# A change to a kernel

A Trainium2 kernel in raw Bass. Each change is traced through the code before it is run; then its result is given, and at the end why.

## The inputs

From the reference program:

~~~python
kernel_name = 'mk_gnn_resnorm_d2_gnn_r32_b40e53'
~~~

The reference program's inputs, by name, type and shape:

~~~text
x: float32 [1250, 512]
src: int32 [20000]
dst: int32 [20000]
edge_attr_32: float32 [20000, 32]
edge_attr_4: float32 [20000, 4]
L0_gnn_W: float32 [512, 512]
L0_gnn_b: float32 [512]
L0_gnn_a: float32 [1024, 1]
L1_gnn_W_pre0: float32 [128, 128]
L1_gnn_b_pre0: float32 [128]
L1_gnn_W_pre1: float32 [128, 128]
L1_gnn_W_nd0: float32 [128, 128]
L1_gnn_b_nd0: float32 [128]
L1_gnn_W_nd1: float32 [128, 128]
L1_gnn_W_g1: float32 [256, 256]
L1_gnn_b_g1: float32 [256]
L1_gnn_W_g2: float32 [256, 256]
L1_gnn_b_g2: float32 [256]
L1_gnn_W_f1: float32 [32, 32]
L1_gnn_W_f2: float32 [32, 512]
L1_gnn_W_s1: float32 [384, 32]
L1_gnn_W_s2: float32 [32, 512]
L1_gnn_W_o0: float32 [128, 128]
L1_gnn_b_o0: float32 [128]
L1_gnn_W_o1: float32 [128, 128]
~~~

## The kernel

This version passes the check below. Parts that the changes do not touch are left out, as marked.

~~~python
import numpy as np
import concourse.bass as bass
from concourse import mybir
from contextlib import ExitStack
F32 = mybir.dt.float32
F32R = mybir.dt.float32r
I32 = mybir.dt.int32
BF16 = mybir.dt.bfloat16
ALU = mybir.AluOpType
ACT = mybir.ActivationFunctionType
AX = mybir.AxisListType
N, D, E = 1250, 512, 20000
MUL, HID, EA, SH = 128, 32, 32, 4
P = 128
NB = -(-N // P)
NPAD = NB * P
LASTN = N - (NB - 1) * P
EP = 125
EC = E // EP
GE = 2 * P
NG = (E + NB * (GE - 1)) // GE
NT = 2 * NG
assert NG % 4 == 0
ROW = EA + SH + 2
IL, JD = EA + SH, EA + SH + 1
XT = D + 2
TC, ONE = D, D + 1
TW = D + 3 * MUL
R = 4
SLOPE = 0.1
EPS = 1e-5
NS = 4
def build(nc, x, src, dst, edge_rows, W, b, a, W_pre0, b_pre0, W_pre1, W_nd0, b_nd0, W_nd1, W_g1, b_g1,
          W_g2, b_g2, W_f1, W_f2, W_s1, W_s2, W_o0, b_o0, W_o1, out):
    ctx = ExitStack()
    with ctx:
        def sb(name, shape, dt=F32, scope=ctx):
            return scope.enter_context(nc.sbuf_tensor(name, shape, dt))
        def sem(name):
            return ctx.enter_context(nc.semaphore(name))
        slots_d = nc.dram_tensor("slots_d", [P * NT, ROW], F32, kind="Internal").ap()
        xt_d = nc.dram_tensor("xt_d", [NPAD, XT], F32, kind="Internal").ap()
        tab_d = nc.dram_tensor("tab_d", [NPAD, TW], F32, kind="Internal").ap()
        ident = sb("ident", [P, P])
# ... lines 45 to 47 left out
        iota = sb("iota", [P, P])
# ... lines 49 to 77 left out
        xj = ring[:, :].rearrange("p (r k w) -> p r k w", r=R, k=2)
        ed = sb("ed", [P, R, 2, ROW])
# ... lines 80 to 119 left out
        ps = ctx.enter_context(nc.psum_tensor("ps", [P, 8, 512], F32))
# ... lines 121 to 137 left out
        vn = [0]
        def link(eng, ins):
            vn[0] += 1
            ins.then_inc(vc, 1)
            eng.wait_ge(vc, vn[0])
        with nc.Block() as block:
            loads = [0]
            @block.sync
            def _(sp):
                sp.dma_start(si[:, 0, :], src.rearrange("(p c) -> p c", p=EP)).then_inc(in_e, 16)
                sp.dma_start(si[:, 1, :], dst.rearrange("(p c) -> p c", p=EP)).then_inc(in_e, 16)
                sp.wait_ge(consts, 1)
                sp.dma_start(xt[:, 0:NB - 1, 0:D], x[0:(NB - 1) * P, :].rearrange("(b p) n -> p b n", p=P)).then_inc(in_x, 16)
                sp.dma_start(xt[0:LASTN, NB - 1, 0:D], x[(NB - 1) * P:N, :]).then_inc(in_x, 16)
                sp.dma_start(er, edge_rows.rearrange("(p c) w -> p c w", p=EP)).then_inc(in_er, 16)
                sp.wait_ge(fill_ready, 1)
                sd = slots_d.rearrange("(p t) w -> p t w", p=P)
                for c in range(NT // 22):
                    sp.dma_start(sd[:, 22 * c:22 * c + 22, :], fill[:, :, :]).then_inc(filled, 16)
                sp.wait_ge(filled, 16 * (NT // 22))
                sp.wait_ge(xt_ready, 1)
                sp.dma_start(xt_d.rearrange("(b p) n -> p b n", p=P), xt[:, :, :]).then_inc(xt_out, 16)
                sp.wait_ge(xt_out, 16)
            @block.scalar
            def _(act):
                def load(dst_, src_):
                    loads[0] += 1
                    act.dma_start(dst_, src_).then_inc(in_w, 16)
                load(W_sb[:, :, :], W.rearrange("(c p) n -> p c n", p=P))
                load(a_bc[:, :, :].rearrange("p c n -> p (c n)"), a.rearrange("n o -> (o n)").partition_broadcast(P))
                load(b_bc[:, :], b.partition_broadcast(P))
                load(bnd_bc[:, :], b_nd0.partition_broadcast(P))
                load(bo_bc[:, :], b_o0.partition_broadcast(P))
                load(bpre[:, :], b_pre0.rearrange("(p o) -> p o", o=1))
                for c in range(2):
                    load(bg1[:, c:c + 1], b_g1[P * c:P * c + P].rearrange("(p o) -> p o", o=1))
                    load(bg2[:, c:c + 1], b_g2[P * c:P * c + P].rearrange("(p o) -> p o", o=1))
                for d_, s_ in ((wpre0, W_pre0), (wpre1, W_pre1), (wnd0, W_nd0), (wnd1, W_nd1), (wo0, W_o0), (wo1, W_o1), (wf1, W_f1)):
                    load(d_[:, :], s_)
                load(wg1[:, :, :], W_g1.rearrange("(c p) n -> p c n", p=P))
                load(wg2[:, :, :], W_g2.rearrange("(c p) n -> p c n", p=P))
                load(ws1[:, :, :], W_s1.rearrange("(c p) n -> p c n", p=P))
                for q in range(4):
                    load(wfull[32 * q:32 * q + 32, 0, :], W_s2)
                    load(wfull[32 * q:32 * q + 32, 1, :], W_f2)
                act.wait_ge(in_w, 16 * loads[0])
                act.wait_ge(wabc_ready, 1)
                act.activation(wa_bc[:, :, :], ps[:, 0:2, :], ACT.Copy).then_inc(wabc_ready, 1)
                act.wait_ge(sbc_ready, 1)
                act.activation(s_bc[:, :, :].rearrange("p b n -> p (b n)"),
                               ps[:, 2:5, :].rearrange("p b n -> p (b n)")[:, 0:NB * P], ACT.Copy).then_inc(sbc_ready, 1)
            NLOADS = 28
            @block.gpsimd
            def _(g):
                g.memset(xt[:, NB - 1, :], 0.0).then_inc(consts, 1)
                g.iota(iota_i[:, :], [[1, P]], base=0, channel_multiplier=0).then_inc(pool_c, 1)
                g.memset(ident[:, :], 0.0).then_inc(pool_c, 1)
                g.memset(ones[:, :], 1.0).then_inc(pool_c, 1)
                g.memset(fill[:, :, :], 0.0).then_inc(pool_c, 1)
                g.wait_ge(pool_c, 4)
                g.tensor_copy(iota[:, :], iota_i[:, :]).then_inc(pool_c, 1)
                g.affine_select(out=ident[:, :], in_=ident[:, :], compare_op=ALU.not_equal, fill=1.0, base=0,
                                pattern=[[-1, P]], channel_multiplier=1).then_inc(pool_c, 1)
                g.affine_select(out=below[:, :], in_=ones[:, :], compare_op=ALU.is_gt, fill=0.0, base=0,
                                pattern=[[1, P]], channel_multiplier=-1).then_inc(pool_c, 1)
                g.memset(fill[:, :, IL], -1.0).then_inc(fill_ready, 1)
                g.memset(odd32[:, :], 0.0).then_inc(pool_c, 1)
                g.memset(upper[:, :], 0.0).then_inc(pool_c, 1)
                g.memset(half[:, :], 0.5).then_inc(pool_c, 1)
                g.memset(epsc[:, :], EPS).then_inc(pool_c, 1)
                g.memset(ones10[:, :], 1.0).then_inc(pool_c, 1)
                g.memset(acc[:, :, :], 0.0).then_inc(pool_c, 1)
                g.wait_ge(pool_c, 13)
                g.affine_select(out=acc[:, NB - 1, D:D + 1], in_=acc[:, NB - 1, D:D + 1], compare_op=ALU.is_gt, fill=1.0,
                                base=LASTN, pattern=[[0, 1]], channel_multiplier=-1).then_inc(pool_c, 1)
# ... lines 213 to 288 left out
            def _(pe):
                pe.wait_ge(pool_c, 14)
                pe.wait_ge(rowtot_ready, 1)
                pe.matmul(ps[:, 5, 0:NB], ones[0:EP, :], rowtot[:, :], start=True, stop=True)
                pe.matmul(ps[0:EP, 6, 0:NB], below[0:EP, 0:EP], rowtot[:, :], start=True, stop=True).then_inc(base_ready, 1)
                pe.wait_ge(wa_ready, 1)
                for h in range(2):
                    for c in range(4):
                        mm = pe.matmul(ps[:, h, P * c:P * c + P], wa[:, c, h:h + 1].to_broadcast([P, P]), ident[:, :],
                                       start=True, stop=True)
                mm.then_inc(wabc_ready, 1)
                pe.wait_ge(score_ready, 1)
                for q in range(NB):
                    mm = pe.matmul(ps[:, 2 + q // 4, P * (q % 4):P * (q % 4) + P],
                                   score[:, 0, q:q + 1].to_broadcast([P, P]), ident[:, :], start=True, stop=True)
                mm.then_inc(sbc_ready, 1)
# ... lines 305 to 308 left out
        with nc.Block() as block:
            @block.vector
            def _(v):
                def batch(c, h, guard):
                    if guard is not None:
                        v.wait_ge(scattered[h], guard)
                    v.tensor_scalar(stage[:, h, :, :].bitcast(I32), er[:, bass.ds(c, NS), :].bitcast(I32), 0, None, ALU.bitwise_or)
                    v.tensor_copy(stage_pos[:, h, :], rowpos[:, bass.ds(c, NS)]).then_inc(staged, 1)
                batch(0, 0, None)
                batch(NS, 1, None)
                with v.Fori(1, EC // (2 * NS)) as i:
                    for h in range(2):
                        batch(i * (2 * NS) + h * NS, h, i * (16 * NS))
            @block.gpsimd
            def _(g):
                with g.Fori(0, EC // (2 * NS)) as i:
                    for h in range(2):
                        g.wait_ge(staged, i * 2 + (h + 1))
                        g.sem_inc(issue, 1)
                        for k in range(NS):
                            g.indirect_dma_start(slots_d[:, :], bass.IndirectOffsetOnAxis(ap=stage_pos[:, h, k:k + 1], axis=0),
                                                 stage[:, h, k, :], None).then_inc(scattered[h], 16)
                for h in range(2):
                    g.wait_ge(scattered[h], 16 * NS * (EC // (2 * NS)))
# ... lines 333 to 349 left out
        acc_done = sem("acc_done")
        issue1 = sem("issue1")
        def pipelined(eng, *stages):
            for i in range(2 * R):
                for lag, step in stages:
                    if i >= lag:
                        step(i - lag, (i - lag) % R, (i - lag) // R + 1)
            with eng.Fori(0, (NG - 2 * R) // R) as j:
                for c in range(R):
                    for lag, step in stages:
                        g0 = 2 * R + c - lag
                        step(j * R + g0, g0 % R, j + (g0 // R + 1))
            for i in range(NG, NG + max(lag for lag, _ in stages)):
                for lag, step in stages:
                    if i - lag < NG:
                        step(i - lag, (i - lag) % R, (i - lag) // R + 1)
        def first(g, m):
            return isinstance(g, int) and g < m
        with nc.Block() as block:
            @block.sync
            def _(sp):
                def load(g, r, n):
                    if not first(g, R):
                        sp.wait_ge(a_done, g - (R - 1))
                    sp.dma_start(ed[:, r, :, :], sd2[:, bass.ds(g * 2, 2), :]).then_inc(ed_in[r], 16)
                pipelined(sp, (0, load))
            @block.gpsimd
            def _(gp):
                def gather(g, r, n):
                    if not first(g, R):
                        gp.wait_ge(row_done, g - (R - 1))
                        gp.sem_inc(issue1, 1)
                    gp.wait_ge(ed_in[r], n * 16)
                    gp.sem_inc(issue1, 1)
                    for k in range(2):
                        gp.indirect_dma_start(xg[:, r, k, :], None, xt_d[:, :],
                                              bass.IndirectOffsetOnAxis(ap=ed[:, r, k, JD:JD + 1].bitcast(I32), axis=0))\
                          .then_inc(xg_in[r], 16)
                pipelined(gp, (0, gather))
            @block.vector
            def _(v):
                def early(g, r, n):
                    blk_r = v.value_load(gblk[0:1, bass.ds(g, 1)], min_val=0, max_val=NB - 1)
                    v.wait_ge(ed_in[r], n * 16)
                    for k in range(2):
                        ins = v.scalar_tensor_tensor(junk2[:, k, :], iota[:, :], ed[:, r, k, IL:IL + 1],
                                                     s_bc[:, bass.ds(blk_r, 1), :].rearrange("p b n -> p (b n)"),
                                                     ALU.is_equal, ALU.mult, accum_out=sv[:, r, k:k + 1])
                    ins.then_inc(s_done, 1)
                    v.wait_ge(s_done, g + 1)
                    v.wait_ge(xg_in[r], n * 32)
                    v.tensor_tensor(z[:, r, :], sv[:, r, :], xg[:, r, :, TC], ALU.add).then_inc(z_done, 1)
                    v.wait_ge(z_done, g + 1)
                    v.scalar_tensor_tensor(zl[:, r, :], z[:, r, :], SLOPE, z[:, r, :], ALU.mult, ALU.max).then_inc(zl_done, 1)
                def late(g, r, n):
                    v.wait_ge(e_done, g + 1)
                    for k in range(2):
                        ins = v.tensor_scalar(aw[:, r, k, :], iota[:, :], ed[:, r, k, IL:IL + 1], ev[:, r, k:k + 1],
                                              ALU.is_equal, ALU.mult)
                    ins.then_inc(a_done, 1)
                def later(g, r, n):
                    blk_r = v.value_load(gblk[0:1, bass.ds(g, 1)], min_val=0, max_val=NB - 1)
                    v.wait_ge(row_done, g + 1)
                    u = r % 2
                    if not first(g, 1):
                        v.wait_ge(acc_done, g)
                    dst_ = acc[:, bass.ds(blk_r, 1), :].rearrange("p b n -> p (b n)")
                    v.tensor_tensor(dst_, dst_, ps[:, 2 * u:2 * u + 2, :].rearrange("p b n -> p (b n)")[:, 0:D + 1],
                                    ALU.add).then_inc(acc_done, 1)
                pipelined(v, (0, early), (1, late), (2, later))
            @block.scalar
            def _(act):
                def body(g, r, n):
                    act.wait_ge(zl_done, g + 1)
                    act.activation(ev[:, r, :], zl[:, r, :], ACT.Exp).then_inc(e_done, 1)
                pipelined(act, (0, body))
            @block.tensor
            def _(pe):
                def body(g, r, n):
                    u = r % 2
                    pe.wait_ge(a_done, g + 1)
                    if not first(g, 2):
                        pe.wait_ge(acc_done, g - 1)
                    for k in range(2):
                        pe.matmul(ps[:, 2 * u, :], aw[:, r, k, :], xg[:, r, k, 0:D], start=(k == 0), stop=(k == 1))
                        mm = pe.matmul(ps[:, 2 * u + 1, 0:1], aw[:, r, k, :], xg[:, r, k, ONE:ONE + 1],
                                       start=(k == 0), stop=(k == 1))
                    mm.then_inc(row_done, 1)
                pipelined(pe, (0, body))
# ... lines 439 to 464 left out
        VN, AN, PN = 20, 9, 8
        def pair_psum(k0, n):
            return ps[:, k0:k0 + n, :]
        with nc.Block() as block:
            @block.vector
            def _(v):
                link(v, v.tensor_tensor(xt[:, :, 0:D], xt[:, :, 0:D], b_bc[:, :].unsqueeze(1).to_broadcast([P, NB, D]), ALU.add))
                with v.Fori(0, NB // 2) as q:
                    vb = q * VN
                    step = [0]
                    def done(ins):
                        step[0] += 1
                        ins.then_inc(q_v, 1)
                    def own():
                        v.wait_ge(q_v, vb + step[0])
                    two = bass.ds(q * 2, 2)
                    done(v.tensor_scalar(rcp[:, :], acc[:, two, D], 1.0, None, ALU.mult))
# ... lines 482 to 610 left out
            def _(sp):
                with sp.Fori(0, NB // 2) as q:
                    sp.wait_ge(q_v, q * VN + 19)
                    sp.dma_start(tab_d[bass.ds(q * GE, GE), :].rearrange("(k p) w -> p k w", p=P), tabrow[:, :, :]).then_inc(tab_out, 16)
                sp.wait_ge(tab_out, 16 * (NB // 2))
            @block.gpsimd
            def _(gp):
                gp.wait_ge(tab_out, 16 * (NB // 2))
                gp.memset(acc[:, :, :], 0.0)
        nodes.close()
        sweep2 = ExitStack()
        oh = sb("oh", [P, R, 2, P], scope=sweep2)
        shr = sb("shr", [P, R, 2, SH], scope=sweep2)
        ohT = sb("ohT", [P, 2, GE], F32R, scope=sweep2)
        eaT = sb("eaT", [HID, 2, GE], scope=sweep2)
        P0c = sb("P0c", [P, 2, P], scope=sweep2)
        prod = sb("prod", [P, 2, 3 * MUL], scope=sweep2)
        ipT = sb("ipT", [P, GE], scope=sweep2)
        lx = sb("lx", [P, 512], scope=sweep2)
        sp_ = sb("sp_", [P, 512], scope=sweep2)
        sph = sb("sph", [P, 512], F32R, scope=sweep2)
        hcomb = sb("hcomb", [P, 2, 512], F32R, scope=sweep2)
        S_sb = sb("S_sb", [P, 2, D], scope=sweep2)
        wv = sb("wv", [P, 2, D], scope=sweep2)
        t1 = sb("t1", [P, 2, P], scope=sweep2)
        dd = sb("dd", [P, 3, 2, P], scope=sweep2)
        bb = sb("bb", [P, 2, P], scope=sweep2)
        cc = sb("cc", [P, 2, 3 * P], scope=sweep2)
        msg = W_sb[:, :, :].rearrange("p (u k) n -> p u k n", u=2)
        ed2 = [sem(f"ed2_{r}") for r in range(R)]
        xj_in = [sem(f"xj_in{r}") for r in range(R)]
        issue2 = sem("issue2")
        oh_ready = sem("oh_ready")
        tr_ready = sem("tr_ready")
# ... lines 645 to 660 left out
        f_ready = sem("f_ready")
        w_done = sem("w_done")
        c_done = sem("c_done")
        lv = sem("lv")
        msg_ready = sem("msg_ready")
        sum_ready = sem("sum_ready")
        acc2_done = sem("acc2_done")
        LV = 4
        psT, psH, psS, psF, psA = ps[:, 0, :], ps[:, 3, :], ps[:, 4, :], ps[:, 5:7, :], ps[:, 7, :]
        def after(eng, s_, count):
            if not (isinstance(count, int) and count <= 0):
                eng.wait_ge(s_, count)
        with nc.Block() as block:
            @block.sync
            def _(sp):
                def load(g, r, n):
                    if not first(g, R):
                        sp.wait_ge(prod_ready, g - (R - 1))
                    sp.dma_start(ed[:, r, :, :], sd2[:, bass.ds(g * 2, 2), :]).then_inc(ed2[r], 16)
                pipelined(sp, (0, load))
            @block.gpsimd
            def _(gp):
                def gather(g, r, n):
                    if not first(g, R):
                        gp.wait_ge(msg_ready, g - (R - 1))
                        gp.sem_inc(issue2, 1)
                    gp.wait_ge(ed2[r], n * 16)
                    gp.sem_inc(issue2, 1)
                    for k in range(2):
                        gp.indirect_dma_start(xj[:, r, k, :], None, tab_d[:, :],
                                              bass.IndirectOffsetOnAxis(ap=ed[:, r, k, JD:JD + 1].bitcast(I32), axis=0))\
                          .then_inc(xj_in[r], 16)
                def vectors(g, r, n):
                    gp.wait_ge(w_done, g + 1)
                    for k in range(2):
                        ins = gp.tensor_tensor(cc[:, k, :].rearrange("p (m n) -> p m n", m=3),
                                               xj[:, r, k, P:D].rearrange("p (m n) -> p m n", m=3),
                                               wv[:, k, P:2 * P].unsqueeze(1).to_broadcast([P, 3, P]), ALU.mult)
                    ins.then_inc(c_done, 1)
                pipelined(gp, (0, gather), (3, vectors))
            @block.tensor
            def _(pe):
                def turn_rows(g, r, n):
                    pe.wait_ge(oh_ready, g + 1)
                    after(pe, ipT_ready, g)
                    after(pe, eaT_ready, g)
                    for k in range(2):
                        pe.transpose(psT[:, P * k:P * k + P], oh[:, r, k, :], ident[:, :])
                    for k in range(2):
                        mm = pe.transpose(psT[0:EA, GE + P * k:GE + P * k + P], ed[:, r, k, 0:EA], ident[:, :])
                    mm.then_inc(tr_ready, 1)
                def sources(g, r, n):
                    u = r % 2
                    blk_r = pe.value_load(gblk[0:1, bass.ds(g, 1)], min_val=0, max_val=NB - 1)
                    pe.wait_ge(ohT_ready, g + 1)
                    after(pe, prod_ready, g)
                    for k in range(2):
                        for part, tab in enumerate((p1h, p1l)):
                            mm = pe.matmul(ps[:, 1 + k, 0:3 * MUL], ohT[:, u, P * k:P * k + P],
                                           tab[:, bass.ds(blk_r, 1), :].rearrange("p b n -> p (b n)"),
                                           start=(part == 0), stop=(part == 1))
                    mm.then_inc(pi_ready, 1)
                def inner(g, r, n):
                    pe.wait_ge(prod_ready, g + 1)
                    pe.wait_ge(eaT_ready, g + 1)
                    for k in range(2):
                        for c in range(3):
                            mm = pe.matmul(psT[:, P * k:P * k + P], prod[:, k, P * c:P * c + P], ident[:, :], is_transpose=True,
                                           start=(c == 0), stop=(c == 2))
                    mm.then_inc(ip_ready, 1)
                def hidden(g, r, n):
                    u = r % 2
                    pe.wait_ge(ipT_ready, g + 1)
                    pe.wait_ge(p0c_ready, g + 1)
                    after(pe, sp_done, g)
                    pe.matmul(psH[:, 0:GE], ws1c[:, :, :].rearrange("p q h -> p (q h)"), ipT[:, :], start=True, stop=False)
                    pe.matmul(psH[:, 0:GE], P0c[:, u, :], ohT[:, u, :].bitcast(F32), start=False, stop=True)
                    pe.matmul(psH[:, GE:512], wf1r[:, :, :].rearrange("p q h -> p (q h)"), eaT[:, u, :],
                              start=True, stop=True).then_inc(hid_ready, 1)
                def factors0(g, r, n):
                    u = r % 2
                    pe.wait_ge(comb_ready, g + 1)
                    after(pe, s_copied, g * 2)
                    pe.matmul(psS, hcomb[:, u, 0:P], wstack[:, 0, :], start=True, stop=True).then_inc(s_ready, 1)
                    after(pe, w_done, g)
                    for k in range(2):
                        mm = pe.matmul(psF[:, k, :], hcomb[:, u, GE + P * k:GE + P * k + P], wstack[:, 1, :], start=True, stop=True)
                    mm.then_inc(f_ready, 1)
                def factors1(g, r, n):
                    u = r % 2
                    pe.wait_ge(s_copied, g * 2 + 1)
                    pe.matmul(psS, hcomb[:, u, P:GE], wstack[:, 0, :], start=True, stop=True).then_inc(s_ready, 1)
                def sums(g, r, n):
                    u = r % 2
                    pe.wait_ge(msg_ready, g + 1)
                    after(pe, acc2_done, g)
                    for k in range(2):
                        mm = pe.matmul(psA, oh[:, r, k, :], msg[:, u, k, :], start=(k == 0), stop=(k == 1))
                    mm.then_inc(sum_ready, 1)
                pipelined(pe, (3, factors0), (1, inner), (3, factors1), (4, sums), (0, turn_rows), (1, hidden), (0, sources))
            @block.scalar
            def _(act):
                def factor_out(g, r, n):
                    for k in range(2):
                        act.wait_ge(s_ready, g * 2 + (k + 1))
                        if k == 0:
                            after(act, w_done, g)
                        act.activation(S_sb[:, k, 0:GE], psS[:, 0:GE], ACT.Copy, scale=shr[:, r, k, 0:1])
                        act.activation(S_sb[:, k, GE:512], psS[:, GE:512], ACT.Copy).then_inc(s_copied, 1)
                def inner_out(g, r, n):
                    act.wait_ge(ip_ready, g + 1)
                    after(act, hid_ready, g)
                    act.activation(ipT[:, :], psT[:, 0:GE], ACT.Copy).then_inc(ipT_ready, 1)
                def rows_out(g, r, n):
                    u = r % 2
                    act.wait_ge(tr_ready, g + 1)
                    after(act, hid_ready, g - 1)
                    act.activation(ohT[:, u, :], psT[:, 0:GE], ACT.Copy).then_inc(ohT_ready, 1)
                    act.activation(eaT[:, u, :], psT[0:EA, GE:512], ACT.Copy).then_inc(eaT_ready, 1)
                def node_part(g, r, n):
                    u = r % 2
                    blk_r = act.value_load(gblk[0:1, bass.ds(g, 1)], min_val=0, max_val=NB - 1)
                    act.activation(P0c[:, u, :], P0[:, bass.ds(blk_r, 1), :].rearrange("p b n -> p (b n)"), ACT.Copy).then_inc(p0c_ready, 1)
                def log_part(g, r, n):
                    act.wait_ge(hid_ready, g + 1)
                    after(act, sp_done, g)
                    act.activation(lx[:, :], psH, ACT.Abs).then_inc(abs_done, 1)
                    act.wait_ge(abs_done, g + 1)
                    act.activation(lx[:, :], lx[:, :], ACT.Exp, scale=-1.0).then_inc(exp_done, 1)
                    act.wait_ge(exp_done, g + 1)
                    act.activation(lx[:, :], lx[:, :], ACT.Ln, scale=0.5, bias=half[:, 0:1]).then_inc(ln_done, 1)
                def high_part(g, r, n):
                    act.wait_ge(sp_done, g + 1)
                    after(act, comb_ready, g)
                    act.activation(sph[:, :], sp_[:, :], ACT.Copy, scale=odd32[:, 0:1]).then_inc(sph_done, 1)
                act.preload_act_table_set("natural_log_exp_and_others")
                pipelined(act, (3, factor_out), (1, inner_out), (2, high_part), (0, node_part), (0, rows_out), (1, log_part))
            @block.vector
            def _(v):
                def sh(r, k, m):
                    return shr[:, r, k, m:m + 1]
                def one_hot(g, r, n):
                    v.wait_ge(ed2[r], n * 16)
                    after(v, sum_ready, g - (R - 1))
                    v.tensor_copy(shr[:, r, :, :], ed[:, r, :, EA:EA + SH])
                    for k in range(2):
                        ins = v.tensor_scalar(oh[:, r, k, :], iota[:, :], ed[:, r, k, IL:IL + 1], None, ALU.is_equal)
                    ins.then_inc(oh_ready, 1)
                def products(g, r, n):
                    v.wait_ge(xj_in[r], n * 32)
                    v.wait_ge(pi_ready, g + 1)
                    after(v, ip_ready, g)
                    v.tensor_tensor(prod[:, :, :], ps[:, 1:3, 0:3 * MUL], xj[:, r, :, D:TW], ALU.mult).then_inc(prod_ready, 1)
                def split(g, r, n):
                    u = r % 2
                    v.wait_ge(sph_done, g + 1)
                    after(v, f_ready, g - 1)
                    after(v, s_ready, g * 2 - 2)
                    v.tensor_tensor(hcomb[:, u, :], sp_[:, :], sph[:, :].bitcast(F32), ALU.subtract).then_inc(comb_ready, 1)
                def softplus(g, r, n):
                    v.wait_ge(ln_done, g + 1)
                    after(v, comb_ready, g)
                    v.scalar_tensor_tensor(sp_[:, :], psH, 0.0, lx[:, :], ALU.max, ALU.add).then_inc(sp_done, 1)
                def messages(g, r, n):
                    u = r % 2
                    v.wait_ge(f_ready, g + 1)
                    v.wait_ge(s_copied, g * 2 + 2)
                    after(v, c_done, g)
                    v.tensor_tensor(wv[:, :, :], S_sb[:, :, :], psF, ALU.mult).then_inc(w_done, 1)
                    after(v, sum_ready, g - 1)
                    after(v, msg_ready, g)
                    lb = g * LV
                    for k in range(2):
                        v.tensor_scalar(dd[:, 0, k, :], xj[:, r, k, P:2 * P], sh(r, k, 1), None, ALU.mult)
                    v.wait_ge(w_done, g + 1)
                    v.tensor_tensor(bb[:, :, :], wv[:, :, GE:3 * P], xj[:, r, :, 0:P], ALU.mult).then_inc(lv, 1)
                    v.tensor_tensor(t1[:, :, :], wv[:, :, 0:P], xj[:, r, :, 0:P], ALU.mult)
                    v.wait_ge(lv, lb + 1)
                    for k in range(2):
                        ins = v.scalar_tensor_tensor(dd[:, 1, k, :], xj[:, r, k, 2 * P:3 * P], sh(r, k, 2), dd[:, 0, k, :], ALU.mult, ALU.add)
                    ins.then_inc(lv, 1)
                    v.wait_ge(lv, lb + 2)
                    for k in range(2):
                        ins = v.scalar_tensor_tensor(dd[:, 2, k, :], xj[:, r, k, 3 * P:D], sh(r, k, 3), dd[:, 1, k, :], ALU.mult, ALU.add)
                    ins.then_inc(lv, 1)
                    v.wait_ge(lv, lb + 3)
                    v.scalar_tensor_tensor(dd[:, 0, :, :], dd[:, 2, :, :], 1.0 / 3.0 ** 0.5, wv[:, :, 3 * P:D], ALU.mult, ALU.mult).then_inc(lv, 1)
                    v.wait_ge(lv, lb + 4)
                    v.tensor_tensor(msg[:, u, :, 0:P], t1[:, :, :], dd[:, 0, :, :], ALU.add)
                    v.wait_ge(c_done, g + 1)
                    for m in range(3):
                        for k in range(2):
                            ins = v.scalar_tensor_tensor(msg[:, u, k, P * (m + 1):P * (m + 2)], bb[:, k, :], sh(r, k, m + 1),
                                                         cc[:, k, P * m:P * m + P], ALU.mult, ALU.add)
                    ins.then_inc(msg_ready, 1)
                def accumulate(g, r, n):
                    blk_r = v.value_load(gblk[0:1, bass.ds(g, 1)], min_val=0, max_val=NB - 1)
                    v.wait_ge(sum_ready, g + 1)
                    after(v, acc2_done, g)
                    dst_ = acc[:, bass.ds(blk_r, 1), 0:D].rearrange("p b n -> p (b n)")
                    v.tensor_tensor(dst_, dst_, psA, ALU.add).then_inc(acc2_done, 1)
                pipelined(v, (1, products), (0, one_hot), (2, split), (3, messages), (1, softplus), (4, accumulate))
        sweep2.close()
# ... lines 864 to 876 left out
        FV = 8
        with nc.Block() as block:
            @block.vector
            def _(v):
                with v.Fori(0, NB // 2) as q:
# ... lines 882 to 886 left out
                    def own():
                        v.wait_ge(f_v, fb + step[0])
                    two = bass.ds(q * 2, 2)
                    done(v.tensor_tensor(ya[:, :, :], acc[:, two, 0:D], selfx[:, two, :], ALU.add))
# ... lines 891 to 920 left out
            def _(act):
                with act.Fori(0, NB // 2) as q:
                    act.wait_ge(f_p, q * 2 + 1)
                    act.activation(yT[:, :, :], pair_psum(0, 2), ACT.Copy).then_inc(f_a, 1)
                    act.wait_ge(f_v, q * FV + 5)
                    act.activation(sd_[:, :], mv[:, :, 1], ACT.Sqrt, bias=epsc[:, 0:1]).then_inc(f_a, 1)
            @block.tensor
            def _(pe):
                with pe.Fori(0, NB // 2) as q:
                    pe.wait_ge(f_v, q * FV + 1)
                    for k in range(2):
                        for c in range(4):
                            mm = pe.transpose(ps[:, k, P * c:P * c + P], ya[:, k, P * c:P * c + P], ident[:, :])
                    mm.then_inc(f_p, 1)
                    pe.wait_ge(f_a, q * 2 + 1)
                    for k in range(2):
                        for c in range(4):
                            mm = pe.matmul(ps[:, 2 + k, P * c:P * c + P], yT[:, k, P * c:P * c + P],
                                           (wo1 if c else wo0)[:, :], start=True, stop=True)
                    mm.then_inc(f_p, 1)
            @block.sync
            def _(sp):
                with sp.Fori(0, NB // 2) as q:
                    sp.wait_ge(f_v, q * FV + 7)
                    sp.dma_start(out[bass.ds(q * GE, GE), :].rearrange("(k p) w -> p k w", p=P), x1c[:, :, :]).then_inc(out_done, 16)
                sp.wait_ge(out_done, 16 * (NB // 2))
def kernel(x, src, dst, edge_attr_32, edge_attr_4, L0_gnn_W, L0_gnn_b, L0_gnn_a, L1_gnn_W_pre0, L1_gnn_b_pre0,
# ... lines 948 to 960 left out
    args = [nc.dram_tensor(n, v.shape, mybir.dt.from_np(v.dtype), kind="ExternalInput").ap() for n, v in arrays.items()]
    o = nc.dram_tensor("out", [NPAD, D], F32, kind="ExternalOutput").ap()
# ... lines 963 to 966 left out
~~~

## The check

Each version is built for the chip and then run in the instruction-level simulator with its race detector on. The run must end, and the outputs must be finite and agree with the reference within bounds. A version can fail by a data race, a semaphore race, a deadlock, NaN or inf, wrong values, a read of memory that it has not written, or a refusal by the build. The simulator fills memory that was never written with NaN and refuses most reads of bytes that still belong to an earlier tile. The race detector takes semaphore waits and drains, with what follows from them, as order. Queue order serves between TensorE's matmuls and transposes, except in the row-tile case below; on another engine it does not order a compute instruction's write after an earlier compute instruction's read, whatever the distance. It also counts as data races, when nothing orders them, two engines on one PSUM bank and 32-partition quadrant, reads included; two matmuls from different row tiles of one tiling mode into one bank and quadrant; and two Pool instructions in which different Q7 cores both read or both write the same 16 partitions, the cores being counted from each operand's start partition. A wait on an engine's compute instruction covers its earlier compute instructions. Most reads of SBUF or PSUM bytes last written under another tensor's name are refused, padding included.

## Change 1, to the kernel above

~~~diff
--- before.py
+++ after.py
@@ -20,13 +20,14 @@
 GE = 2 * P
 NG = (E + NB * (GE - 1)) // GE
 NT = 2 * NG
-assert NG % 4 == 0
 ROW = EA + SH + 2
 IL, JD = EA + SH, EA + SH + 1
 XT = D + 2
 TC, ONE = D, D + 1
 TW = D + 3 * MUL
 R = 4
+U = 8
+assert NG % U == 0 and U % R == 0
 SLOPE = 0.1
 EPS = 1e-5
 NS = 4
@@ -350,32 +351,34 @@
         acc_done = sem("acc_done")
         issue1 = sem("issue1")
         def pipelined(eng, *stages):
-            for i in range(2 * R):
+            for i in range(U):
                 for lag, step in stages:
                     if i >= lag:
-                        step(i - lag, (i - lag) % R, (i - lag) // R + 1)
-            with eng.Fori(0, (NG - 2 * R) // R) as j:
-                for c in range(R):
+                        step(i - lag, i - lag, (i - lag) // R + 1)
+            with eng.Fori(0, (NG - U) // U) as j:
+                for i in range(U):
                     for lag, step in stages:
-                        g0 = 2 * R + c - lag
-                        step(j * R + g0, g0 % R, j + (g0 // R + 1))
+                        g0 = U + i - lag
+                        step(j * U + g0, g0 % U, j * (U // R) + (g0 // R + 1))
             for i in range(NG, NG + max(lag for lag, _ in stages)):
                 for lag, step in stages:
                     if i - lag < NG:
-                        step(i - lag, (i - lag) % R, (i - lag) // R + 1)
+                        step(i - lag, (i - lag) % U, (i - lag) // R + 1)
         def first(g, m):
             return isinstance(g, int) and g < m
         with nc.Block() as block:
             @block.sync
             def _(sp):
-                def load(g, r, n):
+                def load(g, c, n):
+                    r = c % R
                     if not first(g, R):
                         sp.wait_ge(a_done, g - (R - 1))
                     sp.dma_start(ed[:, r, :, :], sd2[:, bass.ds(g * 2, 2), :]).then_inc(ed_in[r], 16)
                 pipelined(sp, (0, load))
             @block.gpsimd
             def _(gp):
-                def gather(g, r, n):
+                def gather(g, c, n):
+                    r = c % R
                     if not first(g, R):
                         gp.wait_ge(row_done, g - (R - 1))
                         gp.sem_inc(issue1, 1)
@@ -388,7 +391,8 @@
                 pipelined(gp, (0, gather))
             @block.vector
             def _(v):
-                def early(g, r, n):
+                def early(g, c, n):
+                    r = c % R
                     blk_r = v.value_load(gblk[0:1, bass.ds(g, 1)], min_val=0, max_val=NB - 1)
                     v.wait_ge(ed_in[r], n * 16)
                     for k in range(2):
@@ -401,13 +405,15 @@
                     v.tensor_tensor(z[:, r, :], sv[:, r, :], xg[:, r, :, TC], ALU.add).then_inc(z_done, 1)
                     v.wait_ge(z_done, g + 1)
                     v.scalar_tensor_tensor(zl[:, r, :], z[:, r, :], SLOPE, z[:, r, :], ALU.mult, ALU.max).then_inc(zl_done, 1)
-                def late(g, r, n):
+                def late(g, c, n):
+                    r = c % R
                     v.wait_ge(e_done, g + 1)
                     for k in range(2):
                         ins = v.tensor_scalar(aw[:, r, k, :], iota[:, :], ed[:, r, k, IL:IL + 1], ev[:, r, k:k + 1],
                                               ALU.is_equal, ALU.mult)
                     ins.then_inc(a_done, 1)
-                def later(g, r, n):
+                def later(g, c, n):
+                    r = c % R
                     blk_r = v.value_load(gblk[0:1, bass.ds(g, 1)], min_val=0, max_val=NB - 1)
                     v.wait_ge(row_done, g + 1)
                     u = r % 2
@@ -419,13 +425,15 @@
                 pipelined(v, (0, early), (1, late), (2, later))
             @block.scalar
             def _(act):
-                def body(g, r, n):
+                def body(g, c, n):
+                    r = c % R
                     act.wait_ge(zl_done, g + 1)
                     act.activation(ev[:, r, :], zl[:, r, :], ACT.Exp).then_inc(e_done, 1)
                 pipelined(act, (0, body))
             @block.tensor
             def _(pe):
-                def body(g, r, n):
+                def body(g, c, n):
+                    r = c % R
                     u = r % 2
                     pe.wait_ge(a_done, g + 1)
                     if not first(g, 2):
@@ -619,8 +627,8 @@
                 gp.memset(acc[:, :, :], 0.0)
         nodes.close()
         sweep2 = ExitStack()
-        oh = sb("oh", [P, R, 2, P], scope=sweep2)
-        shr = sb("shr", [P, R, 2, SH], scope=sweep2)
+        oh = sb("oh", [P, U, 2, P], scope=sweep2)
+        shr = sb("shr", [P, U, 2, SH], scope=sweep2)
         ohT = sb("ohT", [P, 2, GE], F32R, scope=sweep2)
         eaT = sb("eaT", [HID, 2, GE], scope=sweep2)
         P0c = sb("P0c", [P, 2, P], scope=sweep2)
@@ -634,8 +642,8 @@
         wv = sb("wv", [P, 2, D], scope=sweep2)
         t1 = sb("t1", [P, 2, P], scope=sweep2)
         dd = sb("dd", [P, 3, 2, P], scope=sweep2)
-        bb = sb("bb", [P, 2, P], scope=sweep2)
-        cc = sb("cc", [P, 2, 3 * P], scope=sweep2)
+        bb = sb("bb", [P, 2, 2, P], scope=sweep2)
+        oh_sh = sb("oh_sh", [P, 2, 2, 3, P], scope=sweep2)
         msg = W_sb[:, :, :].rearrange("p (u k) n -> p u k n", u=2)
         ed2 = [sem(f"ed2_{r}") for r in range(R)]
         xj_in = [sem(f"xj_in{r}") for r in range(R)]
@@ -661,6 +669,7 @@
         f_ready = sem("f_ready")
         w_done = sem("w_done")
         c_done = sem("c_done")
+        oh_sh_ready = sem("oh_sh_ready")
         lv = sem("lv")
         msg_ready = sem("msg_ready")
         sum_ready = sem("sum_ready")
@@ -673,15 +682,19 @@
         with nc.Block() as block:
             @block.sync
             def _(sp):
-                def load(g, r, n):
+                def load(g, c, n):
+                    r = c % R
                     if not first(g, R):
                         sp.wait_ge(prod_ready, g - (R - 1))
                     sp.dma_start(ed[:, r, :, :], sd2[:, bass.ds(g * 2, 2), :]).then_inc(ed2[r], 16)
                 pipelined(sp, (0, load))
             @block.gpsimd
             def _(gp):
-                def gather(g, r, n):
+                def gather(g, c, n):
+                    r = c % R
                     if not first(g, R):
+                        gp.wait_ge(c_done, g - (R - 1))
+                        gp.sem_inc(issue2, 1)
                         gp.wait_ge(msg_ready, g - (R - 1))
                         gp.sem_inc(issue2, 1)
                     gp.wait_ge(ed2[r], n * 16)
@@ -690,26 +703,31 @@
                         gp.indirect_dma_start(xj[:, r, k, :], None, tab_d[:, :],
                                               bass.IndirectOffsetOnAxis(ap=ed[:, r, k, JD:JD + 1].bitcast(I32), axis=0))\
                           .then_inc(xj_in[r], 16)
-                def vectors(g, r, n):
+                def vectors(g, c, n):
+                    r = c % R
+                    u = c % 2
+                    after(gp, sum_ready, g - 1)
                     gp.wait_ge(w_done, g + 1)
                     for k in range(2):
-                        ins = gp.tensor_tensor(cc[:, k, :].rearrange("p (m n) -> p m n", m=3),
+                        ins = gp.tensor_tensor(msg[:, u, k, P:D].rearrange("p (m n) -> p m n", m=3),
                                                xj[:, r, k, P:D].rearrange("p (m n) -> p m n", m=3),
                                                wv[:, k, P:2 * P].unsqueeze(1).to_broadcast([P, 3, P]), ALU.mult)
                     ins.then_inc(c_done, 1)
                 pipelined(gp, (0, gather), (3, vectors))
             @block.tensor
             def _(pe):
-                def turn_rows(g, r, n):
+                def turn_rows(g, c, n):
+                    r = c % R
                     pe.wait_ge(oh_ready, g + 1)
                     after(pe, ipT_ready, g)
                     after(pe, eaT_ready, g)
                     for k in range(2):
-                        pe.transpose(psT[:, P * k:P * k + P], oh[:, r, k, :], ident[:, :])
+                        pe.transpose(psT[:, P * k:P * k + P], oh[:, c, k, :], ident[:, :])
                     for k in range(2):
                         mm = pe.transpose(psT[0:EA, GE + P * k:GE + P * k + P], ed[:, r, k, 0:EA], ident[:, :])
                     mm.then_inc(tr_ready, 1)
-                def sources(g, r, n):
+                def sources(g, c, n):
+                    r = c % R
                     u = r % 2
                     blk_r = pe.value_load(gblk[0:1, bass.ds(g, 1)], min_val=0, max_val=NB - 1)
                     pe.wait_ge(ohT_ready, g + 1)
@@ -720,15 +738,17 @@
                                            tab[:, bass.ds(blk_r, 1), :].rearrange("p b n -> p (b n)"),
                                            start=(part == 0), stop=(part == 1))
                     mm.then_inc(pi_ready, 1)
-                def inner(g, r, n):
+                def inner(g, c, n):
+                    r = c % R
                     pe.wait_ge(prod_ready, g + 1)
                     pe.wait_ge(eaT_ready, g + 1)
                     for k in range(2):
-                        for c in range(3):
-                            mm = pe.matmul(psT[:, P * k:P * k + P], prod[:, k, P * c:P * c + P], ident[:, :], is_transpose=True,
-                                           start=(c == 0), stop=(c == 2))
+                        for m in range(3):
+                            mm = pe.matmul(psT[:, P * k:P * k + P], prod[:, k, P * m:P * m + P], ident[:, :], is_transpose=True,
+                                           start=(m == 0), stop=(m == 2))
                     mm.then_inc(ip_ready, 1)
-                def hidden(g, r, n):
+                def hidden(g, c, n):
+                    r = c % R
                     u = r % 2
                     pe.wait_ge(ipT_ready, g + 1)
                     pe.wait_ge(p0c_ready, g + 1)
@@ -737,7 +757,8 @@
                     pe.matmul(psH[:, 0:GE], P0c[:, u, :], ohT[:, u, :].bitcast(F32), start=False, stop=True)
                     pe.matmul(psH[:, GE:512], wf1r[:, :, :].rearrange("p q h -> p (q h)"), eaT[:, u, :],
                               start=True, stop=True).then_inc(hid_ready, 1)
-                def factors0(g, r, n):
+                def factors0(g, c, n):
+                    r = c % R
                     u = r % 2
                     pe.wait_ge(comb_ready, g + 1)
                     after(pe, s_copied, g * 2)
@@ -746,42 +767,61 @@
                     for k in range(2):
                         mm = pe.matmul(psF[:, k, :], hcomb[:, u, GE + P * k:GE + P * k + P], wstack[:, 1, :], start=True, stop=True)
                     mm.then_inc(f_ready, 1)
-                def factors1(g, r, n):
+                def factors1(g, c, n):
+                    r = c % R
                     u = r % 2
                     pe.wait_ge(s_copied, g * 2 + 1)
                     pe.matmul(psS, hcomb[:, u, P:GE], wstack[:, 0, :], start=True, stop=True).then_inc(s_ready, 1)
-                def sums(g, r, n):
+                def sums(g, c, n):
+                    r = c % R
                     u = r % 2
                     pe.wait_ge(msg_ready, g + 1)
+                    pe.wait_ge(c_done, g + 1)
+                    pe.wait_ge(oh_sh_ready, g + 1)
                     after(pe, acc2_done, g)
-                    for k in range(2):
-                        mm = pe.matmul(psA, oh[:, r, k, :], msg[:, u, k, :], start=(k == 0), stop=(k == 1))
+                    pe.matmul(psA, oh[:, c, 0, :], msg[:, u, 0, :], start=True, stop=False)
+                    for k in range(2):
+                        for m in range(3):
+                            pe.matmul(psA[:, P * (m + 1):P * (m + 2)], oh_sh[:, u, k, m, :], bb[:, u, k, :], start=False, stop=False)
+                    mm = pe.matmul(psA, oh[:, c, 1, :], msg[:, u, 1, :], start=False, stop=True)
                     mm.then_inc(sum_ready, 1)
                 pipelined(pe, (3, factors0), (1, inner), (3, factors1), (4, sums), (0, turn_rows), (1, hidden), (0, sources))
             @block.scalar
             def _(act):
-                def factor_out(g, r, n):
+                def factor_out(g, c, n):
+                    r = c % R
                     for k in range(2):
                         act.wait_ge(s_ready, g * 2 + (k + 1))
                         if k == 0:
                             after(act, w_done, g)
-                        act.activation(S_sb[:, k, 0:GE], psS[:, 0:GE], ACT.Copy, scale=shr[:, r, k, 0:1])
+                        act.activation(S_sb[:, k, 0:GE], psS[:, 0:GE], ACT.Copy, scale=shr[:, c, k, 0:1])
                         act.activation(S_sb[:, k, GE:512], psS[:, GE:512], ACT.Copy).then_inc(s_copied, 1)
-                def inner_out(g, r, n):
+                def scaled_rows(g, c, n):
+                    r, u = c % R, c % 2
+                    after(act, sum_ready, g - 1)
+                    for k in range(2):
+                        for m in range(3):
+                            ins = act.activation(oh_sh[:, u, k, m, :], oh[:, c, k, :], ACT.Copy, scale=shr[:, c, k, m + 1:m + 2])
+                    ins.then_inc(oh_sh_ready, 1)
+                def inner_out(g, c, n):
+                    r = c % R
                     act.wait_ge(ip_ready, g + 1)
                     after(act, hid_ready, g)
                     act.activation(ipT[:, :], psT[:, 0:GE], ACT.Copy).then_inc(ipT_ready, 1)
-                def rows_out(g, r, n):
+                def rows_out(g, c, n):
+                    r = c % R
                     u = r % 2
                     act.wait_ge(tr_ready, g + 1)
                     after(act, hid_ready, g - 1)
                     act.activation(ohT[:, u, :], psT[:, 0:GE], ACT.Copy).then_inc(ohT_ready, 1)
                     act.activation(eaT[:, u, :], psT[0:EA, GE:512], ACT.Copy).then_inc(eaT_ready, 1)
-                def node_part(g, r, n):
+                def node_part(g, c, n):
+                    r = c % R
                     u = r % 2
                     blk_r = act.value_load(gblk[0:1, bass.ds(g, 1)], min_val=0, max_val=NB - 1)
                     act.activation(P0c[:, u, :], P0[:, bass.ds(blk_r, 1), :].rearrange("p b n -> p (b n)"), ACT.Copy).then_inc(p0c_ready, 1)
-                def log_part(g, r, n):
+                def log_part(g, c, n):
+                    r = c % R
                     act.wait_ge(hid_ready, g + 1)
                     after(act, sp_done, g)
                     act.activation(lx[:, :], psH, ACT.Abs).then_inc(abs_done, 1)
@@ -789,39 +829,45 @@
                     act.activation(lx[:, :], lx[:, :], ACT.Exp, scale=-1.0).then_inc(exp_done, 1)
                     act.wait_ge(exp_done, g + 1)
                     act.activation(lx[:, :], lx[:, :], ACT.Ln, scale=0.5, bias=half[:, 0:1]).then_inc(ln_done, 1)
-                def high_part(g, r, n):
+                def high_part(g, c, n):
+                    r = c % R
                     act.wait_ge(sp_done, g + 1)
                     after(act, comb_ready, g)
                     act.activation(sph[:, :], sp_[:, :], ACT.Copy, scale=odd32[:, 0:1]).then_inc(sph_done, 1)
                 act.preload_act_table_set("natural_log_exp_and_others")
-                pipelined(act, (3, factor_out), (1, inner_out), (2, high_part), (0, node_part), (0, rows_out), (1, log_part))
+                pipelined(act, (3, factor_out), (1, inner_out), (2, high_part), (0, node_part), (0, rows_out), (1, log_part), (3, scaled_rows))
             @block.vector
             def _(v):
-                def sh(r, k, m):
-                    return shr[:, r, k, m:m + 1]
-                def one_hot(g, r, n):
+                def sh(c, k, m):
+                    return shr[:, c, k, m:m + 1]
+                def one_hot(g, c, n):
+                    r = c % R
                     v.wait_ge(ed2[r], n * 16)
-                    after(v, sum_ready, g - (R - 1))
-                    v.tensor_copy(shr[:, r, :, :], ed[:, r, :, EA:EA + SH])
-                    for k in range(2):
-                        ins = v.tensor_scalar(oh[:, r, k, :], iota[:, :], ed[:, r, k, IL:IL + 1], None, ALU.is_equal)
+                    after(v, sum_ready, g - (U - 1))
+                    v.tensor_copy(shr[:, c, :, :], ed[:, r, :, EA:EA + SH])
+                    for k in range(2):
+                        ins = v.tensor_scalar(oh[:, c, k, :], iota[:, :], ed[:, r, k, IL:IL + 1], None, ALU.is_equal)
                     ins.then_inc(oh_ready, 1)
-                def products(g, r, n):
+                def products(g, c, n):
+                    r = c % R
                     v.wait_ge(xj_in[r], n * 32)
                     v.wait_ge(pi_ready, g + 1)
                     after(v, ip_ready, g)
                     v.tensor_tensor(prod[:, :, :], ps[:, 1:3, 0:3 * MUL], xj[:, r, :, D:TW], ALU.mult).then_inc(prod_ready, 1)
-                def split(g, r, n):
+                def split(g, c, n):
+                    r = c % R
                     u = r % 2
                     v.wait_ge(sph_done, g + 1)
                     after(v, f_ready, g - 1)
                     after(v, s_ready, g * 2 - 2)
                     v.tensor_tensor(hcomb[:, u, :], sp_[:, :], sph[:, :].bitcast(F32), ALU.subtract).then_inc(comb_ready, 1)
-                def softplus(g, r, n):
+                def softplus(g, c, n):
+                    r = c % R
                     v.wait_ge(ln_done, g + 1)
                     after(v, comb_ready, g)
                     v.scalar_tensor_tensor(sp_[:, :], psH, 0.0, lx[:, :], ALU.max, ALU.add).then_inc(sp_done, 1)
-                def messages(g, r, n):
+                def messages(g, c, n):
+                    r = c % R
                     u = r % 2
                     v.wait_ge(f_ready, g + 1)
                     v.wait_ge(s_copied, g * 2 + 2)
@@ -831,29 +877,24 @@
                     after(v, msg_ready, g)
                     lb = g * LV
                     for k in range(2):
-                        v.tensor_scalar(dd[:, 0, k, :], xj[:, r, k, P:2 * P], sh(r, k, 1), None, ALU.mult)
+                        v.tensor_scalar(dd[:, 0, k, :], xj[:, r, k, P:2 * P], sh(c, k, 1), None, ALU.mult)
                     v.wait_ge(w_done, g + 1)
-                    v.tensor_tensor(bb[:, :, :], wv[:, :, GE:3 * P], xj[:, r, :, 0:P], ALU.mult).then_inc(lv, 1)
+                    v.tensor_tensor(bb[:, u, :, :], wv[:, :, GE:3 * P], xj[:, r, :, 0:P], ALU.mult).then_inc(lv, 1)
                     v.tensor_tensor(t1[:, :, :], wv[:, :, 0:P], xj[:, r, :, 0:P], ALU.mult)
                     v.wait_ge(lv, lb + 1)
                     for k in range(2):
-                        ins = v.scalar_tensor_tensor(dd[:, 1, k, :], xj[:, r, k, 2 * P:3 * P], sh(r, k, 2), dd[:, 0, k, :], ALU.mult, ALU.add)
+                        ins = v.scalar_tensor_tensor(dd[:, 1, k, :], xj[:, r, k, 2 * P:3 * P], sh(c, k, 2), dd[:, 0, k, :], ALU.mult, ALU.add)
                     ins.then_inc(lv, 1)
                     v.wait_ge(lv, lb + 2)
                     for k in range(2):
-                        ins = v.scalar_tensor_tensor(dd[:, 2, k, :], xj[:, r, k, 3 * P:D], sh(r, k, 3), dd[:, 1, k, :], ALU.mult, ALU.add)
+                        ins = v.scalar_tensor_tensor(dd[:, 2, k, :], xj[:, r, k, 3 * P:D], sh(c, k, 3), dd[:, 1, k, :], ALU.mult, ALU.add)
                     ins.then_inc(lv, 1)
                     v.wait_ge(lv, lb + 3)
                     v.scalar_tensor_tensor(dd[:, 0, :, :], dd[:, 2, :, :], 1.0 / 3.0 ** 0.5, wv[:, :, 3 * P:D], ALU.mult, ALU.mult).then_inc(lv, 1)
                     v.wait_ge(lv, lb + 4)
-                    v.tensor_tensor(msg[:, u, :, 0:P], t1[:, :, :], dd[:, 0, :, :], ALU.add)
-                    v.wait_ge(c_done, g + 1)
-                    for m in range(3):
-                        for k in range(2):
-                            ins = v.scalar_tensor_tensor(msg[:, u, k, P * (m + 1):P * (m + 2)], bb[:, k, :], sh(r, k, m + 1),
-                                                         cc[:, k, P * m:P * m + P], ALU.mult, ALU.add)
-                    ins.then_inc(msg_ready, 1)
-                def accumulate(g, r, n):
+                    v.tensor_tensor(msg[:, u, :, 0:P], t1[:, :, :], dd[:, 0, :, :], ALU.add).then_inc(msg_ready, 1)
+                def accumulate(g, c, n):
+                    r = c % R
                     blk_r = v.value_load(gblk[0:1, bass.ds(g, 1)], min_val=0, max_val=NB - 1)
                     v.wait_ge(sum_ready, g + 1)
                     after(v, acc2_done, g)
~~~

### Trace

**1. The diff in order.**
- Constants: `U = 8` and a new assert on NG.
- `pipelined`: loop body of 8 groups; the second argument is now c = g mod 8.
- First sweep: each step derives `r = c % R`.
- Buffers: `oh` and `shr` get U slots, `bb` gets 2, `cc` goes, `oh_sh` [P,2,2,3,P] comes. New semaphore `oh_sh_ready`.
- Pool: `gather` also waits on `c_done`; `vectors` writes `msg[:, u, k, P:D]` after waiting on `sum_ready`.
- TensorE: slot c of `oh`; `inner` renames its loop variable; `sums` issues 8 matmuls into bank 7 and has two more waits.
- ScalarE: `factor_out` uses slot c; new stage `scaled_rows` at lag 3.
- VectorE: `one_hot` waits `g - (U - 1)`; `messages` drops its final loop and its second `c_done` wait, and signals on the 0:P add.

**2. Does the pipeline visit each group once with the right n?** NG = (20000 + 10*255)//256 = 88, and 88 % 8 = 0. The prologue covers i = 0..7 and the loop has (88-8)//8 = 10 trips, i = 8..87. The tail runs to i = 91 for lag 4. At j=0, i=0, lag 4: g = 4, c = 4, n = 0 + 4//4 + 1 = 2, which equals 4//4 + 1. At j=5, i=3, lag 3: g = 48, c = 8%8 = 0, n = 10 + 2 + 1 = 13 = 48//4 + 1. At j=9, i=7, lag 0: g = 87, c = 15%8 = 7, n = 18 + 3 + 1 = 22. In the tail, g = 87 at lag 4 gets c = 7. Since 4 and 2 divide 8, `c % R` and `c % 2` match g mod 4 and g mod 2. The numbering holds.

**3. Do the integer guards still match?** In the loop g is symbolic and at least 8 - 4 = 4, so `first(g, R)` at lag 0 correctly waits from g = 8. `after(v, sum_ready, g - (U - 1))` is skipped for g ≤ 7 and asks for 1 at g = 8. Both agree with slot reuse.

**4. Name collisions from the new c.** `inner` would have shadowed c, but its loop is now `for m in range(3)`. `sums` uses m and k. `messages` uses `sh(c, k, ...)`, and `sh` indexes `shr[:, c, ...]`. None clash.

**5. Slot reuse of `oh` and `shr`.** `one_hot(g)` overwrites slot c last used by g-8 and waits `sum_ready` ≥ g-7, met by `sums(g-8)`. The readers are `turn_rows`, `sums`, `scaled_rows`, `factor_out` and `messages`. `sums(g-8)` waited `msg_ready` and `oh_sh_ready` ≥ g-7. These cover the VectorE reads and `scaled_rows`, and `factor_out` comes before `scaled_rows` on ScalarE. The relaxed bound is covered by the extra slots.

**6. Does `scaled_rows` read `oh` before it is written?** It has no `oh_ready` wait of its own. `rows_out(g)` on ScalarE, three iterations earlier, executed `act.wait_ge(tr_ready, g + 1)`. That increment follows TensorE's `pe.wait_ge(oh_ready, g + 1)`. `oh_ready` sits on the last `oh` write, which covers both k halves and the preceding `shr` copy. The read is ordered through semaphores.

**7. `oh_sh` and `bb`, two slots each.** `scaled_rows(g)` writes slot g%2 after `sum_ready` ≥ g-1, so `sums(g-2)` has finished. `messages(g)` writes `bb[:, u]` after `after(v, sum_ready, g - 1)`, the same condition. For g = 0 and 1 the slots are fresh. `sums(g)` reads `oh_sh` after `oh_sh_ready` ≥ g+1, which is on the sixth activation. It reads `bb` after `msg_ready` ≥ g+1, on a later VectorE instruction.

**8. `msg` now has two writers.** Pool writes columns P:D and VectorE columns 0:P, so the bytes are disjoint. Pool waits `after(gp, sum_ready, g - 1)`, which frees slot u from `sums(g-2)`. TensorE adds `pe.wait_ge(c_done, g + 1)`, covering both k writes. The name stays `W_sb`, so no read crosses names. All operands are in SBUF, which suits Pool; both Pool instructions start at partition 0, so each core keeps its own 16 partitions.

**9. What relied on the removed wait `v.wait_ge(c_done, g + 1)`?** `wv` is rewritten by `messages(g+1)`, which still executes `after(v, c_done, g)`, i.e. `c_done` ≥ g+1 for that group. VectorE's own reads of `wv` in group g precede `v.wait_ge(lv, lb + 4)`. `xj` also lost protection through `msg_ready`; `gather` now waits `c_done` ≥ g-3 besides `msg_ready` ≥ g-3. `products` reads `xj` earlier on VectorE than the `msg_ready` signal. `dd` and `t1` are protected by `after(v, msg_ready, g)`, since the signalling add is their last reader. Nothing is left uncovered.

**10. Accumulation in bank 7.** The first matmul, start=True over 512 columns, clears and sets every bit. The Trainium skill's PSUM page says a matmul without `first_mm` adds where the bit is set. The six narrow matmuls add into columns 128(m+1) to 128(m+2), and the last wide one adds over all 512. The bank is free because of `after(pe, acc2_done, g)`. The contraction is 128 rows, so no row tiles arise.

**11. Is the algebra the same?** Before: ohᵀ(bb·sh + cc). Now: ohᵀcc + (oh·sh)ᵀbb, with `shr[:, c, k, m + 1:m + 2]` matching the old `sh(r, k, m+1)`. Pool's product is the former `cc`. Only fp32 rounding order differs.

**12. Can the new waits form a cycle?** At iteration i ScalarE ends with `scaled_rows(i-3)`, needing `sums(i-5)` from TensorE iteration i-1. `sums(i-4)` at iteration i needs `scaled_rows(i-4)` from ScalarE iteration i-1. Before reaching it, ScalarE i-1 needs `hidden(i-2)` and `turn_rows(i-1)`, both in TensorE iteration i-1. Pool's `vectors(i-3)` needs `sums(i-5)` and `messages(i-3)`, and `messages(i-3)` needs only `c_done` ≥ i-3 from Pool iteration i-1. `gather(i)` needs `vectors(i-4)`, issued one iteration before. Every edge goes back in time, and the tail runs through g = 87 on each engine.

**13. Semaphores and space.** `msg_ready`, `c_done` and `oh_sh_ready` each have one incrementing engine. SBUF grows per partition by 4096 (`oh`) + 128 (`shr`) + 1024 (`bb`) + 6144 (`oh_sh`) - 3072 (`cc`) = 8320 bytes. Many allocations are left out, so the total cannot be formed; this remains a modest risk. The doubled body also emits more `value_load`s, whose register handling is not shown.

**14. Weighing.** The riskiest new access is `scaled_rows` reading `oh[:, c, k, :]` without its own wait, closed by `act.wait_ge(tr_ready, g + 1)` after `pe.wait_ge(oh_ready, g + 1)`. Next is Pool's write to `msg`, closed by the two `sum_ready` and `c_done` waits. No printed line yields a failure, so a pass is forecast, with space for the larger buffers as the main doubt.

Verdict before the run: it passes the check (chance of passing: 80 in 100).

### Result

The version passed the check.

## Why change 1 passed

A near version failed with a data race:

~~~text
RaceCondition: Single-core race (core 0)
WRITE(shr) without proper synchronization with prior op READ(shr) which is Activation instruction #204, but this WRITE is only synchronized with Activation instructions through #203.
Prior Instruction I-3716 : ACT Activation out=[dt.float32@oh_sh_set:[[1536, 128], [1, 128]]] in=[dt.float32@oh_set:[[2048, 128], [1, 128]], 0, dt.float32@shr_set+1:[[32, 128], [1, 1]], 0] func=ActivationFunctionType.Copy 
Current Instruction I-4522 : DVE TensorCopy wait:S[ed2_0]>=32 out=[dt.float32@shr_set:[[32, 128], [1, 8]]] in=[dt.float32@ed_set+32:[[304, 128], [38, 2], [1, 4]]] 
~~~

From that version to this one (the hunks that bear on the fault; 4 others are left out):

~~~diff
--- before.py
+++ after.py
@@ -629,5 +629,5 @@
         sweep2 = ExitStack()
         oh = sb("oh", [P, U, 2, P], scope=sweep2)
-        shr = sb("shr", [P, R, 2, SH], scope=sweep2)
+        shr = sb("shr", [P, U, 2, SH], scope=sweep2)
         ohT = sb("ohT", [P, 2, GE], F32R, scope=sweep2)
         eaT = sb("eaT", [HID, 2, GE], scope=sweep2)
@@ -802,5 +802,5 @@
                     for k in range(2):
                         for m in range(3):
-                            ins = act.activation(oh_sh[:, u, k, m, :], oh[:, c, k, :], ACT.Copy, scale=shr[:, r, k, m + 1:m + 2])
+                            ins = act.activation(oh_sh[:, u, k, m, :], oh[:, c, k, :], ACT.Copy, scale=shr[:, c, k, m + 1:m + 2])
                     ins.then_inc(oh_sh_ready, 1)
                 def inner_out(g, c, n):
@@ -839,11 +839,11 @@
             @block.vector
             def _(v):
-                def sh(r, k, m):
-                    return shr[:, r, k, m:m + 1]
+                def sh(c, k, m):
+                    return shr[:, c, k, m:m + 1]
                 def one_hot(g, c, n):
                     r = c % R
                     v.wait_ge(ed2[r], n * 16)
                     after(v, sum_ready, g - (U - 1))
-                    v.tensor_copy(shr[:, r, :, :], ed[:, r, :, EA:EA + SH])
+                    v.tensor_copy(shr[:, c, :, :], ed[:, r, :, EA:EA + SH])
                     for k in range(2):
                         ins = v.tensor_scalar(oh[:, c, k, :], iota[:, :], ed[:, r, k, IL:IL + 1], None, ALU.is_equal)
~~~

The easiest place to break was reuse of `shr`. This change relaxes the `one_hot` guard to `after(v, sum_ready, g - (U - 1))`, which asks for nothing until g = 8, and adds a late ScalarE reader, `scaled_rows`. What keeps it right is `shr = sb("shr", [P, U, 2, SH], scope=sweep2)` with `shr[:, c, ...]` at every use: slot c is rewritten by g only after `sums(g-8)`, which itself waited `oh_sh_ready` and `msg_ready`.

The near version kept R slots under the same guard. Its message names a `TensorCopy` with `ed2_0>=32`, so n = 2, r = 0, g = 4. There `4 - 7` is not positive and no wait is emitted. The read, ACT #204, takes `shr_set+1` and writes the start of `oh_sh`: `scaled_rows(0)`, k = 0, m = 0. VectorE had waited only through #203, likely the `Ln` of `log_part(2)`, which stands just before it on ScalarE.

The rule comes from the check and the message: a compute instruction's write to a reused slot needs a wait or an explicit drain that covers its last reader. The kernel before the change had R slots too, but its guard was `g - (R - 1)`.

On a chip. No chip run of this version is shown, and a pass in the simulator leaves that open.

The trace in hindsight. The forecast was right. Step 5 decided it: `shr` and `oh` both have U slots, and `sums(g-8)` covers the ScalarE and VectorE readers through `oh_sh_ready` and `msg_ready`, while `turn_rows` stands before it on TensorE. The counts in steps 2, 3, 10 and 13 recompute as stated, 8320 bytes included. Step 3's "waits from g = 8" holds for the loop alone: in the prologue the code under `not first(g, R)` already waits from g = 4, as the R slots of `ed` and `xj` need. Step 12's "Every edge goes back in time" is too strong: `vectors(i-3)` waits on `messages(i-3)`, both lag 3, so that edge stays inside one iteration; no cycle follows. Step 14 ranked the first `oh` read as riskiest, while the near version broke on the reuse of `shr`, which step 5 had closed. The open doubts of step 13, space and the extra `value_load`s, rested on left-out lines; the pass settles them for this build.

To carry over. When a slot-reuse guard is relaxed from R to U groups, check that every buffer it protects has U slots and is indexed modulo U by every reader, above all by a reader added on another engine.
